# A change to a kernel

A Trainium2 kernel in Tile for eight cores. Each change is traced through the code before it is run; then its result is given, and at the end why.

## The inputs

From the reference program:

~~~python
kernel_name = 'mk_adj_ffn_d1_adj_r2_a5049e'
~~~

The reference program's inputs, by name, type and shape, before any split over the cores:

~~~text
x: bfloat16 [10000, 128]
adj: bfloat16 [10000, 10000]
L0_gnn_item_feat: bfloat16 [10000, 128]
L0_gnn_W_item: bfloat16 [128, 128]
L0_gnn_b_item: bfloat16 [128]
L0_gnn_W_user: bfloat16 [128, 128]
L0_gnn_b_user: bfloat16 [128]
L0_ffn_gate_w: bfloat16 [128, 8]
L0_ffn_gate_b: bfloat16 [8]
L0_ffn_W1: bfloat16 [8, 128, 256]
L0_ffn_b1: bfloat16 [8, 256]
L0_ffn_W2: bfloat16 [8, 256, 128]
L0_ffn_b2: bfloat16 [8, 128]
~~~

## The kernel

This version passes the check below.

~~~python
from concourse import bass, mybir
from concourse.kernels.custom_comms.operand import get_peer_info
from concourse.libnrt import ArmIdentity, PhysicalAddress
BF = mybir.dt.bfloat16
F32 = mybir.dt.float32
U32 = mybir.dt.uint32
ALU = mybir.AluOpType
ACT = mybir.ActivationFunctionType
ET = mybir.EngineType
NBLK = 10
ROWS = 1250
QC = 2500
NB = 40
FS = 320
FO = 32
NCH = 4
CB = NB // NCH
RANKS = list(range(8))
GROUPS = [(0, 4), (4, 7), (7, 8), (8, 9), (9, 10)]
PHYS = {ArmIdentity(k, n=128).logical: k for k in range(128)}
def route(logical):
    return get_peer_info(PhysicalAddress.from_phys(PHYS[logical]), PhysicalAddress.from_phys(PHYS[logical - logical % 8]))
def input_shard_spec():
    ax = ("core_a", "core_b", "hbm")
    return {"x": (ax, None), "adj": (ax, None)}
def kernel(tc, ins, outs):
    nc = tc.nc
    adj, x, feat = ins["adj"], ins["x"], ins["L0_gnn_item_feat"]
    out = outs[0]
    with (
        tc.sbuf_pool(name="const", bufs=1) as cp,
        tc.sbuf_pool(name="tr", bufs=2) as tp,
        tc.sbuf_pool(name="work", bufs=3) as wp,
        tc.sbuf_pool(name="work2", bufs=2) as wp2,
        tc.psum_pool(name="pagg", bufs=2) as pagg,
        tc.psum_pool(name="pmisc", bufs=1) as pm,
        tc.psum_pool(name="ph", bufs=2) as ph,
    ):
        nat = [cp.tile([128, 4, 4, 640], BF, name=f"nat{i}") for i in range(3)]
        F = cp.tile([128, NB, FS], BF, name="F")
        xs = cp.tile([128, NBLK, 128], BF, name="xs")
        w1 = cp.tile([128, 8, 256], BF, name="w1")
        w2 = cp.tile([128, 8, 2, 128], BF, name="w2")
        every = [cp.tile([128, 8, b - a, 128], BF, name=f"every{a}") for a, b in GROUPS]
        def ob(blk):
            i, (a, _) = next((i, g) for i, g in enumerate(GROUPS) if g[0] <= blk < g[1])
            return every[i][:, 0, blk - a, :]
        xnT = cp.tile([128, NBLK, 128], BF, name="xnT")
        mv1 = cp.tile([128, NBLK, 2], F32, name="mv1")
        rs1 = cp.tile([128, NBLK], F32, name="rs1")
        b1 = cp.tile([128, 2, 8], F32, name="b1")
        sa = [cp.tile([128, 131], BF, name=f"sa{i}") for i in range(2)]
        cwp = [cp.tile([128, 128], BF, name=f"cwp{i}") for i in range(2)]
        ys = [pm.tile([128, 4, 128], F32, name=f"y{i}") for i in range(2)]
        y = lambda e: ys[e % 2][:, e // 2 % 4, :]
        bank = lambda name: pm.tile([128, 512], F32, name=name)
        W = lambda name, shape, dt=F32: wp.tile(shape, dt, name=name)
        def load_adj(blk, ch):
            n = nat[blk % 3]
            c0 = ch * CB * 64
            w = min(CB * 64, QC - c0)
            if blk == 3:
                nc.sync.dma_start(out=w2[:, 2 * ch:2 * ch + 2],
                                  in_=ins["L0_ffn_W2"][2 * ch:2 * ch + 2].rearrange("e (p k) d -> p e k d", k=2))
            for g in range(4):
                col = g * QC + c0
                rows = (adj[:1152, col:col + w].rearrange("(r j b) c -> b j r c", j=32, b=9)[blk] if blk < 9
                        else adj[ROWS - 128:, col:col + w].rearrange("(r j) c -> j r c", j=32))
                nc.sync.dma_start(out=n[g * 32:g * 32 + 32, ch, :, :w], in_=rows)
        def load_feat(ch):
            b0 = ch * CB
            b1_ = min(b0 + CB, NB - 1)
            for g in range(4):
                src = feat[g * QC:(g + 1) * QC, :]
                nc.sync.dma_start(
                    out=F[g * 32:g * 32 + 32, b0:b1_, FO:FO + 256],
                    in_=src[b0 * 64:b1_ * 64, :].rearrange("(b i q) c -> i b (q c)", i=32, q=2))
                if ch == NCH - 1:
                    nc.sync.dma_start(
                        out=F[g * 32:g * 32 + 2, NB - 1, FO:FO + 256],
                        in_=src[39 * 64:, :].rearrange("(i q) c -> i (q c)", q=2))
        def small(name, shape, src):
            t = cp.tile(shape, BF, name=name)
            nc.gpsimd.dma_start(out=t[:], in_=src)
            return t
        Ts, Ps = {}, {}
        def transpose_unit(blk, ch):
            if ch == 0:
                Ts[blk] = tp.tile([128, NB, 4, 32], U32, name="T")
            n = nat[blk % 3][:].bitcast(U32)
            nc.vector.transpose(
                out=Ts[blk][:, ch * CB:(ch + 1) * CB].rearrange("p b r j -> p r b j"),
                in_=n[:, ch, :, :].rearrange("p r (b i) -> p r b i", i=32))
        def stream_unit(blk, b0, n_):
            if b0 == 0:
                Ps[blk] = pagg.tile([128, 512], F32, name="P")
            Tb = Ts[blk][:].rearrange("p b r j -> p b (r j)").bitcast(BF).rearrange("p b (u q) -> p b u q", q=2)
            for b in range(b0, b0 + n_):
                for q in range(2):
                    nc.tensor.matmul(
                        Ps[blk][:, q:q + 129], lhsT=Tb[:, b, :, q], rhs=F[:, b, FO - 1 + q * 129:FO - 1 + q * 129 + 129],
                        start=(b == 0 and q == 0), stop=(b == NB - 1 and q == 1), skip_group_check=True)
        prologue = tc.manual_schedule(engines={ET.PE, ET.DVE, ET.Activation, ET.Pool, ET.SP})
        prologue.__enter__()
        nc.vector.memset(F[:, NB - 1, :], 0.0)
        nc.vector.memset(F[:, :, FO - 1:FO], 1.0)
        nc.vector.memset(F[:, :, FO + 256:FO + 257], 1.0)
        warm = cp.tile([1, 8], F32, name="warm")
        nc.vector.memset(warm[:], 0.0)
        nc.scalar.activation(out=warm[:], in_=warm[:], func=ACT.Gelu)
        wi_n = cp.tile([128, 128], BF, name="wi_n")
        wu_n = cp.tile([128, 128], BF, name="wu_n")
        for ch in range(NCH):
            load_adj(0, ch)
            load_feat(ch)
            if ch == 0:
                nc.sync.dma_start(out=xs[:, :9, :], in_=x[:1152, :].rearrange("(p b) c -> p b c", b=9))
            if ch == 1:
                nc.sync.dma_start(out=wi_n[:], in_=ins["L0_gnn_W_item"][:, :])
                nc.sync.dma_start(out=wu_n[:], in_=ins["L0_gnn_W_user"][:, :])
        ones = cp.tile([128, 128], F32, name="ones")
        nc.vector.memset(ones[:], 1.0)
        wi_p = cp.tile([128, 2, 128], BF, name="wi_p")
        nc.vector.memset(wi_p[:], 0.0)
        gb8 = cp.tile([128, 8], BF, name="gb8")
        nc.vector.memset(gb8[:], 0.0)
        b2 = cp.tile([128, 128], BF, name="b2")
        nc.vector.memset(b2[:], 0.0)
        b1n = cp.tile([128, 256], BF, name="b1n")
        nc.vector.memset(b1n[:], 0.0)
        mhalf = cp.tile([128, NBLK], F32, name="mhalf")
        nc.vector.memset(mhalf[:], -0.5)
        nc.gpsimd.memset(nat[0][:, 3, :, QC - 1920:], 0.0)
        ident = cp.tile([128, 128], F32, name="ident")
        nc.gpsimd.affine_select(out=ident[:], in_=ones[:], pattern=[[-1, 128]], base=0,
                                channel_multiplier=1, compare_op=ALU.is_equal, fill=0.0)
        identb = cp.tile([128, 128], BF, name="identb")
        nc.scalar.copy(out=identb[:], in_=ident[:])
        row = lambda e: identb[:, e:e + 1].broadcast_to([128, 128])
        nc.gpsimd.dma_start(out=xs[:, 9, :], in_=x[ROWS - 128:, :])
        nc.gpsimd.dma_start(out=b1n[0:8, :], in_=ins["L0_ffn_b1"][:, :])
        nc.gpsimd.dma_start(out=wi_p[:, 0, 0:1], in_=ins["L0_gnn_b_item"][:, None])
        nc.gpsimd.dma_start(out=wi_p[:, 1, 126:127], in_=ins["L0_gnn_b_item"][:, None])
        nc.gpsimd.dma_start(out=wi_p[:, 1, 127:128], in_=ins["L0_gnn_b_user"][:, None])
        nc.gpsimd.dma_start(out=gb8[0:1, :], in_=ins["L0_ffn_gate_b"][None, :])
        gw_b = small("gw_b", [128, 8], ins["L0_ffn_gate_w"][:, :])
        nc.gpsimd.dma_start(out=b2[0:8, :], in_=ins["L0_ffn_b2"][:, :])
        for t in sa:
            nc.gpsimd.memset(t[:, 130:131], 1.0)
        for t in cwp:
            nc.gpsimd.memset(t[:], 0.0)
        for i in (1, 2):
            nc.gpsimd.memset(nat[i][:, 3, :, QC - 1920:], 0.0)
        wiT = cp.tile([128, 2, 128], BF, name="wiT")
        wuT = cp.tile([128, 128], BF, name="wuT")
        gw = cp.tile([128, 8], BF, name="gw")
        iota = cp.tile([128, 8], F32, name="iota")
        for ch in range(NCH):
            load_adj(1, ch)
        for ch in range(NCH):
            nc.sync.dma_start(out=w1[:, 2 * ch:2 * ch + 2], in_=ins["L0_ffn_W1"][2 * ch:2 * ch + 2].rearrange("e d h -> d e h"))
            load_adj(2, ch)
        def ln_stats(b0, b1_):
            for blk in range(b0, b1_):
                st = wp.tile([128, 6], F32, name="st1")
                nc.vector.bn_stats(out=st[:], in_=xs[:, blk, :])
                nc.vector.bn_aggr(out=mv1[:, blk, :], in_=st[:])
        def ln_x():
            for blk in range(NBLK):
                nc.vector.tensor_scalar(out=ob(blk), in0=xs[:, blk, :], scalar1=mv1[:, blk, 0:1],
                                        scalar2=rs1[:, blk:blk + 1], op0=ALU.subtract, op1=ALU.mult)
        def ln_xT(b0, b1_):
            ptb = bank("C")[:].bitcast(BF)
            for blk in range(b0, b1_):
                nc.tensor.transpose(ptb[:, (blk - b0) * 128:(blk - b0 + 1) * 128], ob(blk), identb[:])
            nc.scalar.copy(out=xnT[:, b0:b1_, :], in_=ptb[:, :(b1_ - b0) * 128])
        def setup_weights():
            ptb = bank("A")[:].bitcast(BF)
            nc.scalar.copy(out=wi_p[:, 0, 1:128], in_=wi_n[:, 0:127])
            nc.scalar.copy(out=wi_p[:, 1, 125:126], in_=wi_n[:, 127:128])
            for k in range(2):
                nc.tensor.transpose(ptb[:, k * 128:k * 128 + 128], wi_p[:, k, :], identb[:])
            nc.tensor.transpose(ptb[:, 256:384], wu_n[:], identb[:])
            for k in range(2):
                nc.tensor.transpose(ptb[:, 384 + 128 * k:512 + 128 * k], b1nv[:, k, :], identb[:])
            nc.scalar.copy(out=wiT[:].rearrange("p k c -> p (k c)"), in_=ptb[:, 0:256])
            nc.scalar.copy(out=wuT[:], in_=ptb[:, 256:384])
            nc.scalar.copy(out=b1[:], in_=ptb[:, 384:640].rearrange("p (k e) -> p k e", k=2)[:, :, 0:8])
            nc.scalar.mul(out=gb8[:], in_=gb8[:], mul=0.5)
            nc.scalar.mul(out=gw[:], in_=gw_b[:], mul=0.5)
        def rstd_x():
            nc.gpsimd.tensor_scalar(out=rs1[:], in0=mv1[:, :, 1], scalar1=1e-5, scalar2=None, op0=ALU.add)
            nc.gpsimd.tensor_tensor(out=rs1[:], in0=rs1[:], in1=mhalf[:], op=ALU.pow)
            for e in range(8):
                nc.gpsimd.memset(iota[:, e:e + 1], float(e))
        def prologue_step(g):
            if g == 0:
                ln_x()
            if g == 2:
                setup_weights()
            if g in (5, 6, 7):
                ln_xT((g - 5) * 4, min((g - 4) * 4, NBLK))
        b1nv = b1n[:].rearrange("e (p k) -> e k p", k=2)
        transpose_unit(0, 0)
        ln_stats(0, 8)
        transpose_unit(0, 1)
        ln_stats(8, 10)
        rstd_x()
        load_adj(3, 0)
        load_adj(3, 1)
        prologue.__exit__(None, None, None)
        w1v = w1[:].rearrange("d e (p k) -> d e k p", k=2)
        class Post:
            def __init__(self, blk):
                self.blk, self.z, self.v, self.w = blk, {}, None, None
            def sums_out(self):
                nc.scalar.copy(out=sa[self.blk % 2][:, 0:130], in_=Ps[self.blk][:, 0:130])
            def sums_T(self):
                ptb = bank("A")[:].bitcast(BF)
                nc.tensor.transpose(ptb[:, 0:128], sa[self.blk % 2][:, 0:128], identb[:])
                nc.tensor.transpose(ptb[:, 128:256], sa[self.blk % 2][:, 3:131], identb[:])
                self.paT = ptb
            def sums_T_out(self):
                self.aT = W("aT", [128, 2, 128], BF)
                nc.scalar.copy(out=self.aT[:].rearrange("p k c -> p (k c)"), in_=self.paT[:, 0:256])
            def gnn(self):
                self.p2 = bank("A")
                p2 = self.p2[:, 0:128]
                nc.tensor.matmul(p2, lhsT=xnT[:, self.blk, :], rhs=wuT[:], start=True, stop=False)
                for k in range(2):
                    nc.tensor.matmul(p2, lhsT=self.aT[:, k, :], rhs=wiT[:, k, :], start=False, stop=(k == 1))
            def resid(self):
                self.x1 = W("x1", [128, 128])
                nc.vector.scalar_tensor_tensor(out=self.x1[:], in0=self.p2[:, 0:128], scalar=0.0, in1=xs[:, self.blk, :],
                                               op0=ALU.max, op1=ALU.add)
            def stats(self):
                self.st = W("st", [128, 6])
                nc.vector.bn_stats(out=self.st[:], in_=self.x1[:])
            def aggr(self):
                self.mv = W("mv", [128, 2])
                nc.vector.bn_aggr(out=self.mv[:], in_=self.st[:])
            def rstd(self):
                self.rs = W("rs", [128, 1])
                nc.gpsimd.tensor_scalar(out=self.rs[:], in0=self.mv[:, 1:2], scalar1=1e-5, scalar2=None, op0=ALU.add)
                nc.gpsimd.tensor_tensor(out=self.rs[:], in0=self.rs[:], in1=mhalf[:, 0:1], op=ALU.pow)
            def shift(self):
                self.nm = W("nm", [128, 1])
                nc.gpsimd.tensor_scalar(out=self.nm[:], in0=self.mv[:, 0:1], scalar1=self.rs[:], scalar2=-1.0, op0=ALU.mult, op1=ALU.mult)
            def norm(self):
                self.xn = W("xn", [128, 128])
                nc.scalar.activation(out=self.xn[:], in_=self.x1[:], func=ACT.Identity, bias=self.nm[:], scale=self.rs[:])
            def norm_dve(self):
                self.xn = W("xn", [128, 128])
                nc.vector.tensor_scalar(out=self.xn[:], in0=self.x1[:], scalar1=self.mv[:, 0:1], scalar2=self.rs[:],
                                        op0=ALU.subtract, op1=ALU.mult)
            def norm_T(self, at="A"):
                self.p3 = bank(at)
                nc.tensor.transpose(self.p3[:, 0:128], self.xn[:], ident[:])
            def split(self):
                nT = W("nT", [128, 128])
                nc.scalar.copy(out=nT[:], in_=self.p3[:, 0:128])
                self.nTb = W("nTb", [128, 128], BF)
                nc.gpsimd.tensor_copy(out=self.nTb[:], in_=nT[:])
                self.lo = W("lo", [128, 128], BF)
                nc.gpsimd.tensor_sub(out=self.lo[:], in0=nT[:], in1=self.nTb[:])
            def hi_dve(self):
                self.nTb = W("nTb", [128, 128], BF)
                nc.vector.tensor_copy(out=self.nTb[:], in_=self.p3[:, 0:128])
            def lo_dve(self):
                self.lo = W("lo", [128, 128], BF)
                nc.vector.tensor_sub(out=self.lo[:], in0=self.p3[:, 0:128], in1=self.nTb[:])
            def gate(self, at="C"):
                self.p4 = bank(at)
                nc.tensor.matmul(self.p4[:, 0:8], lhsT=row(0), rhs=gb8[:], start=True, stop=False)
                nc.tensor.matmul(self.p4[:, 0:8], lhsT=self.nTb[:], rhs=gw[:], start=False, stop=False)
                nc.tensor.matmul(self.p4[:, 0:8], lhsT=self.lo[:], rhs=gw[:], start=False, stop=True)
            def top(self):
                self.mx = W("mx", [128, 8])
                nc.vector.max(out=self.mx[:], in_=self.p4[:, 0:8])
            def top_i(self):
                self.ix = W("ix", [128, 8], U32)
                nc.vector.max_index(out=self.ix[:], in_max=self.mx[:], in_values=self.p4[:, 0:8])
            def tanh(self):
                self.th = W("th", [128, 8])
                nc.scalar.activation(out=self.th[:], in_=self.p4[:, 0:8], func=ACT.Tanh, scale=-1.0, bias=self.mx[:, 0:1])
            def mask(self):
                eng = nc.gpsimd
                ixf = W("ixf", [128, 2])
                eng.tensor_copy(out=ixf[:], in_=self.ix[:, 0:2])
                m0 = W("m0", [128, 8])
                eng.tensor_scalar(out=m0[:], in0=iota[:], scalar1=ixf[:, 0:1], scalar2=None, op0=ALU.is_equal)
                self.m = W("m1", [128, 8])
                eng.tensor_scalar(out=self.m[:], in0=iota[:], scalar1=ixf[:, 1:2], scalar2=None, op0=ALU.is_equal)
                eng.tensor_add(out=self.m[:], in0=self.m[:], in1=m0[:])
            def den(self):
                self.de = W("de", [128, 8])
                nc.vector.tensor_scalar(out=self.de[:], in0=self.th[:], scalar1=1.0, scalar2=None, op0=ALU.add)
            def den_r(self):
                nc.vector.reciprocal(out=self.de[:], in_=self.de[:])
            def exps(self):
                self.sm = W("sm", [128, 1])
                self.ex = W("ex", [128, 8])
                nc.vector.scalar_tensor_tensor(out=self.ex[:], in0=self.th[:], scalar=1.0, in1=self.de[:],
                                               op0=ALU.subtract, op1=ALU.mult, accum_out=self.sm[:])
            def sum_r(self):
                nc.vector.reciprocal(out=self.sm[:], in_=self.sm[:])
            def weights(self):
                self.cw = W("cw", [128, 8])
                nc.vector.scalar_tensor_tensor(out=self.cw[:], in0=self.ex[:], scalar=self.sm[:], in1=self.m[:],
                                               op0=ALU.mult, op1=ALU.mult)
            def weights_b(self):
                nc.gpsimd.tensor_copy(out=cwp[self.blk % 2][:, 0:8], in_=self.cw[:])
            def weights_T(self):
                ptb = bank("C")[:].bitcast(BF)
                nc.tensor.transpose(ptb[:, 0:128], cwp[self.blk % 2][:], identb[:])
                self.pcT = ptb
            def weights_T_out(self):
                self.cT = W("cT", [128, 128], BF)
                nc.scalar.copy(out=self.cT[:], in_=self.pcT[:, 0:128])
            def bias2(self):
                self.p6 = bank("C")
                nc.tensor.matmul(self.p6[:, 0:128], lhsT=self.cT[:], rhs=b2[:], start=True, stop=True)
            def resid2(self):
                self.w = W("w", [128, 128])
                nc.vector.tensor_add(out=self.w[:], in0=self.p6[:, 0:128], in1=self.x1[:])
            def ffn1(self, e):
                if e == 0:
                    self.h1 = wp2.tile([128, 16, 128], BF, name="h1")
                hp = self.hp = ph.tile([128, 4, 128], F32, name="hp")
                for k in range(2):
                    nc.tensor.matmul(hp[:, k, :], lhsT=w1v[:, e, k, :], rhs=self.nTb[:], start=True, stop=True)
            def gelu(self, e, hp=None):
                for k in range(2):
                    nc.scalar.activation(out=self.h1[:, 2 * e + k, :], in_=(hp or self.hp)[:, k, :], func=ACT.Gelu,
                                         bias=b1[:, k, e:e + 1])
            def ffn1_pair(self, c4):
                if not hasattr(self, "hps"):
                    self.h1, self.hps = tp.tile([128, 16, 128], BF, name="T"), {}
                hp = self.hps[c4] = ph.tile([128, 4, 128], F32, name="hp")
                for k in range(4):
                    nc.tensor.matmul(hp[:, k, :], lhsT=b1nv[:, k % 2, :], rhs=row(c4 * 2 + k // 2),
                                     start=(k == 0), stop=False, skip_group_check=True)
                for k in range(4):
                    nc.tensor.matmul(hp[:, k, :], lhsT=w1v[:, c4 * 2 + k // 2, k % 2, :], rhs=self.nTb[:],
                                     start=False, stop=True, skip_group_check=True)
            def gelu_pair(self, c4):
                nc.scalar.activation(out=self.h1[:, c4 * 4:c4 * 4 + 4, :], in_=self.hps[c4][:], func=ACT.Gelu)
            def ffn2(self, e, y=y, bias=False):
                if bias:
                    nc.tensor.matmul(y(e), lhsT=row(e), rhs=b2[:], start=True, stop=False)
                for k in range(2):
                    nc.tensor.matmul(y(e), lhsT=self.h1[:, 2 * e + k, :], rhs=w2[:, e, k, :],
                                     start=(k == 0 and not bias), stop=(k == 1))
            def scale(self, e, y=y, name=None):
                self.z[e] = wp2.tile([128, 128], F32, name=name or f"z{e % 4}")
                nc.scalar.activation(out=self.z[e][:], in_=y(e), func=ACT.Identity, scale=self.cw[:, e:e + 1])
            def add(self, e):
                nc.gpsimd.tensor_add(out=self.z[e][:], in0=self.z[e][:], in1=self.z[e - 1][:])
            def finish(self):
                nc.gpsimd.tensor_add(out=ob(self.blk), in0=self.z[7][:], in1=self.w[:])
            def acc(self, e, y):
                if e % 2:
                    t, first = W("v", [128, 128]), self.v
                    self.v = t
                else:
                    t, first = W("w", [128, 128]), self.w or self.x1
                    self.w = t
                if first is None:
                    nc.vector.tensor_scalar(out=t[:], in0=y(e), scalar1=self.cw[:, e:e + 1], scalar2=None, op0=ALU.mult)
                else:
                    nc.vector.scalar_tensor_tensor(out=t[:], in0=y(e), scalar=self.cw[:, e:e + 1], in1=first[:],
                                                   op0=ALU.mult, op1=ALU.add)
            def join(self):
                nc.vector.tensor_add(out=ob(self.blk), in0=self.v[:], in1=self.w[:])
            def op(self, o, part):
                o_y, o_z = (17, 18) if self.blk == 0 else (11, 16)
                if part == 0:
                    if o == 5: self.norm()
                    if o_z <= o < o_z + 8: self.scale(o - o_z)
                    if o_z + 2 <= o < o_z + 9: self.add(o - o_z - 1)
                    if o == o_z + 9: self.finish()
                if part == 1:
                    if o == 0: self.sums_out()
                    if o == 1:
                        self.sums_T()
                        self.sums_T_out()
                    if o == 2: self.gnn()
                    if o == 3:
                        self.resid()
                        self.stats()
                        self.aggr()
                        self.rstd()
                        self.shift()
                    if o == 6:
                        self.norm_T()
                        self.split()
                    if o == 8: self.gate()
                    if o == 9: self.top()
                    if o == 10:
                        self.top_i()
                        self.tanh()
                    if o == 11:
                        self.mask()
                        self.den()
                    if o == 12: self.den_r()
                    if o == 13: self.exps()
                    if o == 14: self.sum_r()
                    if o == 15:
                        self.weights()
                        self.weights_b()
                    if o == 19:
                        self.weights_T()
                        self.weights_T_out()
                    if o == 20: self.bias2()
                    if o == 21: self.resid2()
                if part == 2:
                    if 8 <= o < 16:
                        self.ffn1(o - 8)
                        self.gelu(o - 8)
                    if o_y <= o < o_y + 8: self.ffn2(o - o_y)
        def send(i):
            for arm in tc.SwitchCoreId([ET.Pool], n=128):
                r = arm.logical % 8
                if r:
                    to = route(arm.logical)
                    cc.remote_dma(every[i][:, r], every[i][:, 0], remote_sem=cc.sems[i], pid=to.peer_pid,
                                  routing_id=to.peer_routing_id, dma_engine_mask=to.peer_dma_mask)
                else:
                    cc.wait_entry_barrier(synchronizes=[every[i][:, 0]])
        def store(i):
            b0, b1_ = GROUPS[i]
            ranks = out[:, :].rearrange("(r i) c -> r i c", r=8)
            for arm in tc.SwitchCoreId([ET.Pool, ET.SP], n=128):
                if arm.logical % 8 == 0:
                    n = sum(route(arm.logical + q).peer_dma_mask.bit_count() for q in RANKS[1:])
                    cc.wait_inc(cc.sems[i], n, acquire=[every[i][:, 1:]])
                    if b1_ <= 9:
                        nc.sync.dma_start(
                            out=ranks[:, :1152].rearrange("r (p b) c -> p r b c", b=9)[:, :, b0:b1_],
                            in_=every[i][:])
                    else:
                        nc.sync.dma_start(out=ranks[:, 1152:].rearrange("r j c -> j r c"), in_=every[i][30:, :, 0, :])
        posts = [Post(b) for b in range(NBLK)]
        with (
            tc.collective(replica_groups=[RANKS], shared_outs=[t[:] for t in every], sems=len(GROUPS)) as cc,
            tc.manual_schedule(engines={ET.PE, ET.DVE, ET.Activation, ET.Pool, ET.SP}),
        ):
            ahead = 1
            for g in range(8 * NBLK):
                k, sl = divmod(g, 8)
                def post(part):
                    for b in range(max(k - 4, 0), k):
                        posts[b].op(g - 8 * (b + 1), part)
                post(0)
                post(2)
                stream_unit(k, sl * 5, 5)
                if g < 8:
                    prologue_step(g)
                post(1)
                if g % 2 == 0:
                    while ahead < min(g // 2 + (1 if g >= 8 else 2), NCH * NBLK - 1):
                        ahead += 1
                        n, ch = divmod(ahead, NCH)
                        transpose_unit(n, ch)
                        if n + 3 < NBLK:
                            load_adj(n + 3, ch)
                if g == 60:
                    send(0)
                if g == 72:
                    store(0)
            p6, p7, p8, p9 = posts[6:]
            banks = {}
            def y8(e):
                if e // 4 not in banks:
                    banks[e // 4] = pagg.tile([128, 4, 128], F32, name="P")
                return banks[e // 4][:, e % 4, :]
            def y9(e):
                if e >= 6:
                    return ys[0][:, e % 2, :]
                at = "CCCCAA"[e]
                if at not in banks:
                    banks[at] = bank(at)[:].rearrange("p (k c) -> p k c", c=128)
                return banks[at][:, e % 4, :]
            yt = {8: y8, 9: y9}
            def experts(p, es):
                for e in es:
                    p.ffn2(e, yt[p.blk], bias=True)
            def y7():
                p7.ffn2(5)
                p7.ffn2(6)
                p7.ffn2(7)
            def a8():
                p8.add(1)
                p8.v = p8.z[1]
            tail = {
                "sa9": p9.sums_out, "T9": p9.sums_T, "aT9": p9.sums_T_out, "gnn9": p9.gnn, "x1_9": p9.resid,
                "bn9": p9.stats, "ag9": p9.aggr, "rs9": p9.rstd, "xn9": p9.norm_dve,
                "a6_7": lambda: p6.add(7), "fin6": p6.finish, "y7": y7,
                "wT7": p7.weights_T, "cT7": p7.weights_T_out, "b27": p7.bias2, "w7": p7.resid2, "fin7": p7.finish,
                "z8_0": lambda: p8.scale(0, y8, "v"), "z8_1": lambda: p8.scale(1, y8, "v"), "a8_1": a8,
                "y8a": lambda: experts(p8, range(4)), "y8b": lambda: experts(p8, range(4, 8)),
                "y9a": lambda: experts(p9, range(4)), "y9b": lambda: experts(p9, (4, 5)),
                "y9c": lambda: experts(p9, (6, 7)),
                "fin8": p8.join, "fin9": p9.join,
            }
            for n, p, at in (("8", p8, "C"), ("9", p9, "A")):
                tail.update({
                    "tr" + n: lambda p=p, at=at: p.norm_T(at), "hi" + n: p.hi_dve, "lo" + n: p.lo_dve,
                    "gate" + n: lambda p=p, at=at: p.gate(at), "mx" + n: p.top, "ix" + n: p.top_i, "th" + n: p.tanh,
                    "mask" + n: p.mask, "den" + n: p.den, "rec" + n: p.den_r, "ex" + n: p.exps, "sr" + n: p.sum_r,
                    "cw" + n: p.weights})
                for c in range(4):
                    tail["f%s%d" % (n, c)] = lambda p=p, c=c: p.ffn1_pair(c)
                    tail["g%s%d" % (n, c)] = lambda p=p, c=c: p.gelu_pair(c)
            for e in range(8):
                tail["z7_%d" % e] = lambda e=e: p7.scale(e)
                tail["a7_%d" % e] = lambda e=e: p7.add(e)
                tail["c8_%d" % e] = lambda e=e: p8.acc(e, y8)
                tail["c9_%d" % e] = lambda e=e: p9.acc(e, y9)
            for i in range(1, len(GROUPS)):
                tail["send%d" % i] = lambda i=i: send(i)
                tail["store%d" % i] = lambda i=i: store(i)
            for name in """
                f81 sa9 a6_7 z7_0 T9 z7_2 gate8 f80 fin6 aT9 mx8 ix8 th8 gnn9 g81 mask8 wT7 den8 y7 x1_9 g80 rec8
                f82 bn9 send1 ex8 cT7 ag9 sr8 z7_1 f83 rs9 cw8 z7_3 g82 b27 y8a w7 a7_1 g83 xn9 a7_2 z7_6 tr9 y8b
                c8_2 z8_1 hi9 a7_3 z8_0 z7_4 lo9 a8_1 f91 z7_5 c8_4 z7_7 a7_4 c8_3 f90 g91 c8_6 a7_5 c8_5 gate9
                g90 mx9 a7_6 f92 c8_7 ix9 th9 fin8 mask9 y9a den9 g92 rec9 ex9 f93 sr9 a7_7 cw9 send3 c9_0 y9b g93
                fin7 c9_1 c9_2 send2 store1 c9_3 y9c c9_4 c9_5 c9_6 c9_7 fin9 send4 store2 store3 store4
            """.split():
                tail[name]()
~~~

## The check

Each version is built for the chip and then run in the instruction-level simulator with its race detector on. The run must end, and the outputs must be finite and agree with the reference within bounds. A version can fail by a data race, a semaphore race, a deadlock, NaN or inf, wrong values, a read of memory that it has not written, or a refusal by the build. The simulator fills memory that was never written with NaN and refuses most reads of bytes that still belong to an earlier tile. Tile gives a tile its slot at its first write; tiles of one tag take their slots in the order in which the code first writes them, while other ready work may be reordered; a deadlock over slots is found when the kernel is built.

## Change 1, to the kernel above

~~~diff
--- before.py
+++ after.py
@@ -16,7 +16,7 @@
 NCH = 4
 CB = NB // NCH
 RANKS = list(range(8))
-GROUPS = [(0, 4), (4, 7), (7, 8), (8, 9), (9, 10)]
+GROUPS = [(0, 4), (4, 7), (7, 9), (9, 10)]
 PHYS = {ArmIdentity(k, n=128).logical: k for k in range(128)}
 def route(logical):
     return get_peer_info(PhysicalAddress.from_phys(PHYS[logical]), PhysicalAddress.from_phys(PHYS[logical - logical % 8]))
@@ -241,8 +241,7 @@
                 nc.vector.bn_aggr(out=self.mv[:], in_=self.st[:])
             def rstd(self):
                 self.rs = W("rs", [128, 1])
-                nc.gpsimd.tensor_scalar(out=self.rs[:], in0=self.mv[:, 1:2], scalar1=1e-5, scalar2=None, op0=ALU.add)
-                nc.gpsimd.tensor_tensor(out=self.rs[:], in0=self.rs[:], in1=mhalf[:, 0:1], op=ALU.pow)
+                nc.gpsimd.tensor_scalar(out=self.rs[:], in0=self.mv[:, 1:2], scalar1=1e-5, scalar2=-0.5, op0=ALU.add, op1=ALU.pow)
             def shift(self):
                 self.nm = W("nm", [128, 1])
                 nc.gpsimd.tensor_scalar(out=self.nm[:], in0=self.mv[:, 0:1], scalar1=self.rs[:], scalar2=-1.0, op0=ALU.mult, op1=ALU.mult)
@@ -446,6 +445,14 @@
             tc.manual_schedule(engines={ET.PE, ET.DVE, ET.Activation, ET.Pool, ET.SP}),
         ):
             ahead = 1
+            def transposes(g):
+                nonlocal ahead
+                while g % 2 == 0 and ahead < min(g // 2 + (1 if g >= 8 else 2), NCH * NBLK - 1):
+                    ahead += 1
+                    n, ch = divmod(ahead, NCH)
+                    transpose_unit(n, ch)
+                    if n + 3 < NBLK:
+                        load_adj(n + 3, ch)
             for g in range(8 * NBLK):
                 k, sl = divmod(g, 8)
                 def post(part):
@@ -455,15 +462,11 @@
                 post(2)
                 stream_unit(k, sl * 5, 5)
                 if g < 8:
+                    transposes(g)
                     prologue_step(g)
                 post(1)
-                if g % 2 == 0:
-                    while ahead < min(g // 2 + (1 if g >= 8 else 2), NCH * NBLK - 1):
-                        ahead += 1
-                        n, ch = divmod(ahead, NCH)
-                        transpose_unit(n, ch)
-                        if n + 3 < NBLK:
-                            load_adj(n + 3, ch)
+                if g >= 8:
+                    transposes(g)
                 if g == 60:
                     send(0)
                 if g == 72:
@@ -521,10 +524,10 @@
                 tail["send%d" % i] = lambda i=i: send(i)
                 tail["store%d" % i] = lambda i=i: store(i)
             for name in """
-                f81 sa9 a6_7 z7_0 T9 z7_2 gate8 f80 fin6 aT9 mx8 ix8 th8 gnn9 g81 mask8 wT7 den8 y7 x1_9 g80 rec8
-                f82 bn9 send1 ex8 cT7 ag9 sr8 z7_1 f83 rs9 cw8 z7_3 g82 b27 y8a w7 a7_1 g83 xn9 a7_2 z7_6 tr9 y8b
-                c8_2 z8_1 hi9 a7_3 z8_0 z7_4 lo9 a8_1 f91 z7_5 c8_4 z7_7 a7_4 c8_3 f90 g91 c8_6 a7_5 c8_5 gate9
-                g90 mx9 a7_6 f92 c8_7 ix9 th9 fin8 mask9 y9a den9 g92 rec9 ex9 f93 sr9 a7_7 cw9 send3 c9_0 y9b g93
-                fin7 c9_1 c9_2 send2 store1 c9_3 y9c c9_4 c9_5 c9_6 c9_7 fin9 send4 store2 store3 store4
+                f81 sa9 a6_7 z7_0 T9 z7_2 gate8 f80 fin6 aT9 mx8 ix8 th8 gnn9 g81 wT7 den8 y7 x1_9 g80 rec8 f82
+                bn9 send1 ex8 cT7 ag9 rs9 mask8 sr8 z7_1 f83 cw8 z7_3 g82 b27 y8a w7 a7_1 g83 xn9 a7_2 z7_6 tr9
+                y8b c8_2 z8_1 hi9 a7_3 z8_0 z7_4 lo9 a8_1 f91 z7_5 c8_4 z7_7 a7_4 c8_3 f90 g91 c8_6 a7_5 c8_5
+                gate9 g90 mx9 a7_6 f92 c8_7 ix9 th9 fin8 mask9 y9a den9 g92 rec9 ex9 f93 sr9 a7_7 cw9 c9_0 y9b g93
+                fin7 send2 store1 c9_1 c9_2 c9_3 y9c c9_4 c9_5 c9_6 c9_7 fin9 send3 store2 store3
             """.split():
                 tail[name]()
~~~

### Trace

1. The diff, hunk by hunk.
- `GROUPS` goes from five entries to four: blocks 7 and 8 share one. This touches the `every` tiles, `ob`, `sems=len(GROUPS)`, and the slices in `send` and `store`.
- `rstd` becomes one Pool `tensor_scalar` with immediates 1e-5 and -0.5, ops add and pow. It touches tag `rs` and drops this method's read of `mhalf`.
- `transposes(g)` replaces the inline `while`. It touches `ahead`, tag `T`, `nat` and the SP loads.
- In the loop, `transposes(g)` comes before `prologue_step(g)` when g < 8, and after `post(1)` otherwise.
- In the tail, `rs9` and `mask8` now follow `ag9`; the old `send3` and the fifth send/store names go; `fin7 send2 store1` precede `c9_1`.

2. Group indices. The tiles are every0 [128,8,4,128], every4 with 3 blocks, every7 with 2 and every9 with 1. Per partition that is 2048 bytes per block, 10 blocks, 20480 bytes, as before. `ob(7)` gives `every[2][:, 0, 0, :]`, `ob(8)` gives `every[2][:, 0, 1, :]`, and `ob(9)` gives `every[3][:, 0, 0, :]`. Growth is zero.

3. Do all names in the tail exist? `for i in range(1, len(GROUPS))` makes i = 1, 2, 3, and the list uses send1 to send3 and store1 to store3. Groups 0 are called at g = 60 and g = 72. No `send4` is left, and `cc.sems[3]` is the last of four. Each index is sent once and stored once.

4. Does `store` take the right branch? i=2 has b1_=9, so `if b1_ <= 9` holds. The destination is `[:, :, 7:9]` of "p r b c", shape [128,8,2,128], against `every[2][:]` of the same shape. i=3 has b1_=10: rows 1152 to 1249 are 98 rows, and `every[3][30:, :, 0, :]` is 98 partitions. Blocks 0..3, 4..6, 7..8 and 9 cover every output row.

5. Is every[2] complete before `send2`? Its source is `every[2][:, 0]`, now two blocks. Block 8 is written by `fin8`, a DVE `tensor_add` in `join`. Block 7 is written by `fin7`, a Pool `tensor_add`. Both names are traced before `send2`: `fin8` after `th9`, `fin7` immediately before. The remote DMA names the whole slice as its source, so Tile has a write dependency on both engines. The old `send3` that preceded `fin7` is gone, so no send reads block 7's bytes early. The same two writers touch disjoint 128-column runs, so they need no order between them.

6. Semaphores. Each remote DMA carries `remote_sem=cc.sems[i]`, and rank 0 waits `cc.wait_inc(cc.sems[i], n, ...)` with n summed over the seven peers' masks. n does not depend on group width, as group 0 with 4 blocks and the old group 2 with 1 use the same formula. Each semaphore still has one send per peer and one wait, so no foreign increment can meet it. Peers write `every[2][:, r]` with r ≥ 1, while rank 0's own compute writes only index 0.

7. Could the earlier `store1` hang rank 0? It may block Pool or SP there until the peers' `send1`. After it in the tail come c9_1..c9_7 and `fin9` (DVE), `y9c` (PE), and on Pool only `send3`. Peers' send1 stands behind `fin6` and depends on rank 0 only through the entry barrier, whose wait, `cc.wait_entry_barrier`, rank 0 meets in send(0) at g=60. No cycle forms.

8. The Pool order near `mask8`. New: a6_7, fin6, send1, rs9, mask8, a7_1. DVE: mx8, ix8, den8, x1_9, rec8, bn9, ex8, ag9, sr8, cw8. `cw8` reads `self.m`, set by mask8, which is traced earlier. Is there a loop cw8 → mask8 → rs9 → ag9? `ag9` and all its DVE predecessors precede cw8. `x1_9` needs gnn9, which needs aT9 and T9, all earlier on PE and ACT and before wT7. `ex8` needs no mask. The chain runs one way. `xn9` comes after rs9.

9. Slots in moved tags. `mask` allocates `ixf`, `m0`, `m1` in block order 7 (g=64+11=75), 8, 9; `rs` is 8 (g=75), then 9. With bufs=3, neither order changes and no tag is shared between rs and mask.
Tag `w` deserves a count: w7, c8_2, c8_4, c8_6, then c9_0, with w7 held until fin7. c8_6 is the fourth tile, but c8_2's last reader is c8_4, earlier on DVE, so a slot frees without fin7. c9_0 then has c8_4's slot, whose reader c8_6 precedes it. c9_2 comes after fin7 in trace order, as before. No wait turns back on itself.

10. `transposes` as Python. `ahead = 1` is a local of `kernel`, so `nonlocal ahead` binds. For g=0 the bound is min(2,39)=2: ahead becomes 2, giving transpose_unit(0,2) and load_adj(3,2). g=2 gives (0,3), g=4 gives (1,0), g=6 gives (1,1). At g=8 the bound is 5 and nothing is added; g=10 bound 6 gives (1,2). At g=78 the bound is 39, reaching (9,3). Odd g skips the loop. The sequence equals the old one.

11. Does moving the transpose before `ln_x` break an order? At g=0 DVE now does transpose(0,2) and then the ten `ln_x` ops. The transpose reads `nat[0]`, written by load_adj(0,2), and writes `Ts[0]`; `ln_x` reads xs, mv1, rs1 and writes `ob`. No byte is shared. PE reads chunk 2 at g=4, b = 20..24, after transposition at g=0. load_adj(3,2) still follows the read of nat[0] chunk 2. At g=2 `setup_weights` is PE and ACT work, and at g=5..7 `ln_xT` reads `ob` written at g=0. `Ts[1]` opens at g=4 as before.

12. The fused `rstd`. Operands: in0 `mv[:,1:2]` in SBUF, fp32; out `rs` fp32 in SBUF; both scalars immediate. No PSUM, so the GpSimd limit is met. The value is (var + 1e-5)^(-0.5), the order op0 then op1, identical in mathematics to the pair; the variance is not negative, so no NaN. It also removes the in-place read of rs. `shift` on Pool already uses two ops in one `tensor_scalar`, and `pow` is already run on Pool through `tensor_tensor`. Whether the builder accepts pow as op1 with an immediate on Pool is not stated by the Trainium skill; nothing printed refuses it. `mhalf` remains defined for `rstd_x`.

13. Weighing. The riskiest new access is send2's two-block read of `every[2][:, 0]`, and it is closed by `fin8 ... fin7 send2` in the list. The mask8 move is closed by `ag9 rs9 mask8 sr8 ... cw8`. What remains open is builder acceptance of the pow immediate, a small risk. The forecast is a pass.

Verdict before the run: it passes the check (chance of passing: 86 in 100).

### Result

The version was refused by the build.

~~~text
AssertionError: tensor_scalar on nc.gpsimd: op0=add and op1=pow must each be one of bypass, add, subtract, mult, max, min, is_equal, is_gt, is_ge, is_le, is_lt, the Pool engine's TENSOR_SCALAR op set (neuron-cc: NCC_IXCG966 "Instruction engine check failed (Pool)"; a bit-vector op pair is a Vector-engine-only form there, NCC_IBIR766). not_equal and the bit-vector ops run on nc.vector.tensor_scalar; divide, pow, mod and abs_max on neither engine's tensor_scalar
~~~

## Trying a fix

Step 12 of the trace left this open: whether the builder takes pow as op1 with an immediate on Pool. The message settles it: on nc.gpsimd, op0=add is in the listed set, op1=pow is not, and nc.vector.tensor_scalar refuses pow as well. The fused line in `rstd` set it off; the pair through `tensor_tensor` must return there.

~~~diff
--- before.py
+++ after.py
@@ -242,5 +242,6 @@
             def rstd(self):
                 self.rs = W("rs", [128, 1])
-                nc.gpsimd.tensor_scalar(out=self.rs[:], in0=self.mv[:, 1:2], scalar1=1e-5, scalar2=-0.5, op0=ALU.add, op1=ALU.pow)
+                nc.gpsimd.tensor_scalar(out=self.rs[:], in0=self.mv[:, 1:2], scalar1=1e-5, scalar2=None, op0=ALU.add)
+                nc.gpsimd.tensor_tensor(out=self.rs[:], in0=self.rs[:], in1=mhalf[:, 0:1], op=ALU.pow)
             def shift(self):
                 self.nm = W("nm", [128, 1])
~~~

The two restored instructions are those of the passing kernel, and `rstd_x` keeps the same pair, so the refusal goes. `mhalf` is still set in the prologue, and no tile is added. The refusal may have hidden a fault in the regrouping, the earlier `transposes` or the new tail order; `send2` follows both `fin8` and `fin7`, and four semaphores match four groups. The remaining risk is a slot deadlock in the tail, which looks small. Chance of passing: 88 in 100.

The patched version passed the check.

The pass confirms the cause: only the `rstd` lines changed, and the build no longer refuses. The patch cures the fault and gives up the fold of the two Pool instructions into one; regrouping, moved transposes and tail order stay. No hunk was tested alone, and the patched version was not run on a chip. The cause's "must return there" is too strong: the message requires `pow` out of `tensor_scalar`, not this particular pair.

## Why change 1 failed

The rule that decides the case comes from the message: each op of a `tensor_scalar` has to belong to the set of the engine that runs it. Before the change the add was the sole op of its `tensor_scalar`, and the power ran as a Pool `tensor_tensor`, a different instruction, with its exponent read from `mhalf`, filled with -0.5.

On a chip. The build refuses this version, so no program exists and nothing reaches a chip.

The trace in hindsight. Step 12 went wrong. It asked the deciding question and closed it with "nothing printed refuses it", which rests on the absence of a rule. Its support was that "`pow` is already run on Pool through `tensor_tensor`" and that `shift` uses two ops in one `tensor_scalar`. Neither carries over: `shift` uses `mult` twice, and a legal op in one instruction says nothing about another.

The code held a hint. `rstd_x` and the old `rstd` both split the work and read -0.5 from a constant tile, `mhalf`. No `tensor_scalar` in the passing kernel, on either engine, uses `pow`. That is evidence rather than proof. Step 13 repeats the error when it calls the `pow` immediate a small risk.

Step 7 also errs: it lets `store1` block Pool. By default `cc.wait_inc` executes nothing and holds no engine; here the store's DMA, this core's later access of the `acquire=` buffer, waits, so only SP, which issues it, can be held there. The step also leaves out `store2` and `store3`, which follow `store1` in the tail.

Step 9's count of tag `w` leaves out `c9_4`, `c9_6` and block 6's `resid2` before w7. The patched version shows no fault there. Step 10 places (9,3) at g=78, but the bound is already 39 at g=76, where (9,3) is issued.

To carry over. When a change puts an op into a `tensor_scalar`, check each op against the set that the engine running it accepts for that instruction; `pow` in one instruction on an engine does not make it legal in another.
